# Two cross-attention layers with expert-routed feed-forward stages between and after them

A Trainium2 kernel in raw Bass, and a series of changes to it. Each change is traced through the code, then its result is given.

One `nc.Block` holds a program for each of five engines, and each program runs `attend_0`, then `feed_forward_0`, then `attend_1`; counting semaphores order the engines. `attend_0` handles pairs of batches in `written_out`, normalises rows, attends over 77 keys, and routes each row to one of eight experts by scattering it into `sorted_x`. `feed_forward_0` runs the shared feed-forward on chunks of four batches and then walks `NTILE` = 39 tiles of sorted rows, loading expert weights by a runtime index and scattering results into `routed`. `attend_1` runs 32 batches through `pipeline`, which interleaves lagged stages with two buffers each. There a padding term is added to the scores on the Tensor engine from `padR`, and a softmax, a projection and a per-row choice among `T` = 8 maps follow.

## The inputs

The reference program's inputs, by name, type and shape:

~~~text
x: float32 [32, 128, 128]
ctx_1024: float32 [32, 77, 128]
mask_BxSxS2_ik1: int32 [32, 128, 77]
mask_BxS2_bf0: bool [32, 77]
g_xattn: float32 [2]
g_ffn: float32 [2]
L0_xattn_Wq: float32 [128, 128]
L0_xattn_bq: float32 [128]
L0_xattn_Wk: float32 [128, 128]
L0_xattn_bk: float32 [128]
L0_xattn_Wv: float32 [128, 128]
L0_xattn_bv: float32 [128]
L0_xattn_ln_gamma: float32 [128]
L0_xattn_ln_beta: float32 [128]
L0_ffn_up: float32 [8, 256, 128]
L0_ffn_gate: float32 [8, 256, 128]
L0_ffn_down: float32 [8, 128, 256]
L0_ffn_router: float32 [8, 128]
L0_ffn_w_up_s: float32 [256, 128]
L0_ffn_w_gate_s: float32 [256, 128]
L0_ffn_w_down_s: float32 [128, 256]
L1_xattn_Wq: float32 [128, 128]
L1_xattn_bq: float32 [128]
L1_xattn_Wk: float32 [128, 128]
L1_xattn_bk: float32 [128]
L1_xattn_Wv: float32 [128, 128]
L1_xattn_bv: float32 [128]
L1_xattn_Wo: float32 [128, 128]
L1_xattn_bo: float32 [128]
L1_xattn_logit_scale: float32 [16]
L1_xattn_bias_table: float32 [257, 16]
L1_ffn_tile_sigs: float32 [8, 128]
L1_ffn_W: float32 [8, 128, 128]
L1_ffn_b: float32 [8, 128]
~~~

## The kernel

This version passes the check below. Parts that the changes do not touch are left out, as marked.

~~~python
from contextlib import ExitStack
import concourse.bass as bass
import numpy as np
from concourse import mybir
F32 = mybir.dt.float32
BF16 = mybir.dt.bfloat16
I32 = mybir.dt.int32
U32 = mybir.dt.uint32
U8 = mybir.dt.uint8
ALU = mybir.AluOpType
ACT = mybir.ActivationFunctionType
AX = mybir.AxisListType
B, S, D = 32, 128, 128
FILLS = 12
SPARE = 128 * FILLS
SK = 77
E, H = 8, 256
HC = H // 128
NH, HD = 16, 8
HG = 4
NCH = NH // HG
T = 8
NTILE = B * S // 128 + E - 1
REGION = B * S + 128
DUMPS = NTILE - B * S // 128
EARLY = 0
LATER = 4
PER_WORD = 4
WORDS = -(-NTILE // PER_WORD)
PAIR = 2
NG = B // PAIR
QB = 8
NQ = B // QB
PIECES = [0, 2, 4, 8, 12, 20, 32]
WA = 2 * D + 8
WB = 3 * D + E
WR = 4 * D + 4
WC = 2 * D + 2 * H + HC * D + T
EPS = 1e-5
NEG = -3.0e38
PADDED = -(2.0 ** 100)
LAST_STATIC = 7
PE_SHARED = {("norm_T", 0): (0, 7), ("sc01", 1): (7, 8), ("norm_T", 1): (8, 9), ("queries", 2): (9, 10), ("T0", 2): (10, 11), ("queries", 3): (11, 12)}
ACT_SHARED = {("norm2", 0): (0, 4), ("xTs", 0): (4, 5), ("qs", 0): (5, 6), ("xTs", 1): (6, 7), ("pe0", 2): (7, 8)}
DVE_SHARED = {("stats2", 0): (0, 4), ("stats2", 1): (4, 5), ("bias0", 2): (5, 7), ("bias2", 2): (7, 8), ("max1", 2): (8, 9), ("sub1", 2): (9, 10), ("max0", 3): (10, 11), ("mix", 4): (11, 12)}
def batches(j):
    first = 2 * j if j < EARLY else B - 2 * LATER + 2 * (j - EARLY)
    return slice(first, first + 2)
# ... lines 49 to 55 left out
C_IDENT = 0
C_TRI = C_IDENT + 128
C_HEAD = C_TRI + 128
C_RANK = C_HEAD + HG
C_SEG = C_RANK + E
C_FIRST = C_SEG + E * (QB + 1)
C_BASE = C_FIRST + E
C_TILE = C_BASE + E
C_ROW = C_TILE + NTILE
C_END = C_ROW + B
def constants():
    c = np.zeros((128, C_END), np.float32)
    p = np.arange(128)
    c[:, C_IDENT:C_TRI] = np.eye(128)
    c[:, C_TRI:C_HEAD] = -(p[:, None] >= p[None, :]).astype(np.float32)
    c[:, C_HEAD:C_RANK] = p[:, None] // HD % HG == np.arange(HG)[None, :]
    c[:, C_RANK:C_SEG] = E - np.arange(E)
    c[:, C_SEG:C_FIRST] = np.arange(E * (QB + 1)) % (QB + 1) != 0
    c[:, C_FIRST:C_BASE] = REGION // 128 * np.arange(E)
    c[:, C_BASE:C_TILE] = REGION * np.arange(E)
    c[:, C_TILE:C_ROW] = 128 * np.arange(NTILE)
    c[:, C_ROW:C_END] = SPARE + 128 * np.arange(B)[None, :] + p[:, None]
    return c
def spare_rows():
    r = np.zeros((FILLS, 128, D + 1), np.float32)
    r[:, :, D] = np.arange(FILLS * 128).reshape(FILLS, 128)
    return r
def wait(eng, sem, value):
    if isinstance(value, int) and value <= 0:
        return
    eng.wait_ge(sem, value)
def apart(eng, started):
    eng.wait_ge(started, 1)
def pipeline(eng, n, stages, ways=2, begin=None):
    first = min(lag for _, lag in stages)
    stages = [(stage, lag - first) for stage, lag in stages]
    span = max(lag for _, lag in stages)
    head = -(-(span + ways) // ways)
    tail = -(-(n + span) // ways)
    def turn(i):
        if begin:
            begin(i)
        for u in range(ways):
            for stage, lag in stages:
                item = ways * i + u - lag
                if isinstance(item, int) and not 0 <= item < n:
                    continue
                stage(item, (u - lag) % ways)
    for i in range(head):
        turn(i)
    with eng.Fori(head, n // ways) as i:
        turn(i)
    for i in range(n // ways, tail):
        turn(i)
def written_out(n, stages):
    first = min(lag for _, lag in stages)
    for turn in range(n + max(lag for _, lag in stages) - first):
        for stage, lag in stages:
            item = turn - (lag - first)
            if 0 <= item < n:
                stage(item)
def landed(eng, sems, item, way):
    eng.wait_ge(sems[way], 16 // len(sems) * (item - way) + 16)
def free(eng, sems, item, way):
    if not (isinstance(item, int) and item < len(sems)):
        eng.wait_ge(sems[way], 16 // len(sems) * (item - way))
def phase(f):
    def run(nc, *rest):
        with ExitStack() as own:
            def sb(name, shape, dt=F32):
                return own.enter_context(nc.sbuf_tensor(name, shape, dt))
            f(nc, sb, *rest)
    return run
def build(nc, a, out):
    with ExitStack() as ctx:
        def sb(name, shape, dt=F32):
            return ctx.enter_context(nc.sbuf_tensor(name, shape, dt))
        def sem(name):
            return ctx.enter_context(nc.semaphore(name))
        def sems(stem, names):
            return {n: sem(f"{stem}_{n}") for n in names.split()}
        banks = ctx.enter_context(nc.psum_tensor("bank", [128, 8, 512], F32))
        bank = [banks[:, i, :] for i in range(8)]
        sorted_x = nc.dram_tensor("sorted_x", (E * REGION + DUMPS * 128, D + 1), F32).ap()
        routed = nc.dram_tensor("routed", (SPARE + B * S, D), F32).ap()
        wide_qk = nc.dram_tensor("wide_qk", (NH, S, SK), F32).ap()
        X = sb("X", [128, B, D])
        XN = sb("XN", [128, B, D + 1])
        XNT = sb("XNT", [128, B, S])
# ... lines 145 to 171 left out
        wv01, wk1, router = wb[:, 0:2 * D], wb[:, 2 * D:3 * D], wb[:, 3 * D:WB]
        rows = sb("rows", [128, WR])
        bv0, gain, shift, bo1 = (rows[:, k * D:(k + 1) * D] for k in range(4))
        gates = rows[:, 4 * D:WR]
        wc = sb("wc", [128, WC])
        wq1, wo1, wgs, wus = wc[:, 0:D], wc[:, D:2 * D], wc[:, 2 * D:2 * D + H], wc[:, 2 * D + H:2 * D + 2 * H]
        wds = wc[:, 2 * D + 2 * H:2 * D + 2 * H + HC * D].rearrange("p (k d) -> p k d", k=HC)
        sgn = wc[:, 2 * D + 2 * H + HC * D:WC]
        wqk = sb("wqk", [128, D])
        centre = sb("centre", [128, 1])
        m0 = sb("m0", [128, 1])
        uq = sb("uq", [128, 1])
        c0 = sb("c0", [128, 1])
        uqB = sb("uqB", [128, 128])
        bv1B = sb("bv1B", [128, 128])
        qscale = sb("qscale", [128, 1])
        qbias = sb("qbias", [128, 1])
        wgu = sb("wgu", [128, E, 2 * H])
        wdn = sb("wdn", [128, E, HC * D])
        w2 = sb("w2", [128, T, D])
        b2 = sb("b2", [T, D])
        biasQ = sb("biasQ", [128, NH, SK])
        padR = sb("padR", [128, B, SK], BF16)
        padRi = sb("padRi", [1, B * SK], U8)
        nmax = sb("nmax", [128, B])
        slot = sb("slot", [128, B], U32)
        tile_experts = sb("tile_experts", [1, WORDS], I32)
        tile_rows = sb("tile_rows", [1, NTILE], I32)
        fill_rows = sb("fill_rows", [1, E], I32)
        QH = [sb(f"QH{u}", [128, E, QB + 1]) for u in range(2)]
        upto = [sb(f"upto{u}", [128, E, QB + 1]) for u in range(2)]
        s_wa, s_wb, s_rows, s_id, s_cst = (sem(f"s_{k}") for k in ("wa", "wb", "rows", "id", "cst"))
        s_late = sem("s_late")
        s_wc = sem("s_wc")
        s_x = [sem(f"s_x{q}") for q in range(len(PIECES) - 1)]
        s_window = sem("s_window")
        s_bias = sem("s_bias")
        s_set = sem("s_set")
        everything(nc, sem, sems, bank, a, out, locals())
@phase
def everything(nc, sb, sem, sems, bank, a, out, m):
# ... lines 213 to 215 left out
    h = attend_0(nc, sb, sem, sems, bank, a, m, f, units)
    with nc.Block() as block:
        @block.sync
        def _(sp):
            h["sp_program"](sp)
            f["sp_program"](sp, h["n_late"])
            g["sp_program"](sp)
        @block.gpsimd
        def _(pool):
            h["pool_program"](pool)
            f["pool_program"](pool, h["scatter"])
            g["pool_program"](pool)
        @block.tensor
        def _(pe):
            h["pe_program"](pe)
            f["pe_program"](pe, h["s"]["wh"])
            g["pe_program"](pe)
        @block.scalar
        def _(act):
            h["act_program"](act)
            f["act_program"](act)
            g["act_program"](act)
        @block.vector
        def _(dve):
            h["dve_program"](dve)
            f["dve_program"](dve, g["clear"], h["n_late"])
            g["dve_program"](dve)
def shared_units(nc, sb, sems, bank, m):
# ... lines 244 to 250 left out
    def gate_up(pe, j, k):
        wait(pe, s["prod"], HC * (j - 1) + k + 1)
        x, into = m["XNT"][:, batches(j), :], bGU(j)[k]
        nc.tensor.matmul(into[:, 0:2 * S], wgs[:, k * 128:k * 128 + 128], x, start=True, stop=True)
        nc.tensor.matmul(into[:, 2 * S:4 * S], wus[:, k * 128:k * 128 + 128], x, start=True, stop=True).then_inc(s["hid"], 1)
    def down(pe, j):
        pe.wait_ge(s["prod"], HC * j + HC)
# ... lines 258 to 263 left out
    def silu(act, j, k):
        act.wait_ge(s["hid"], HC * j + k + 1)
        wait(act, s["prod"], HC * (j - 1) + k + 1)
        nc.scalar.activation(sg[k][:, own], bGU(j)[k][:, 0:2 * S], ACT.Silu).then_inc(s["silu"], 1)
    def product(dve, j, k):
        dve.wait_ge(s["silu"], HC * j + k + 1)
        wait(dve, s["down"], j - 1)
        nc.vector.tensor_tensor(hT[j % 2][k][:, own], sg[k][:, own], bGU(j)[k][:, 2 * S:4 * S], ALU.mult).then_inc(s["prod"], 1)
    def add(dve, j):
        dve.wait_ge(s["down"], j + 1)
        x = X[:, batches(j), :]
        nc.vector.tensor_tensor(x, x, bDN(j)[:, 0:2 * S].rearrange("p (b d) -> p b d", b=2), ALU.add).then_inc(s["add"], 1)
    return locals()
def attend_0(nc, sb, sem, sems, bank, a, m, f, units):
# ... lines 278 to 287 left out
    PK = PAIR * SK
# ... lines 289 to 291 left out
    M = [sb(f"M{u}", [128, PK]) for u in two]
# ... lines 293 to 297 left out
    P = [sb(f"P{u}", [128, PAIR, SK]) for u in two]
    PT = [halves(units["hT"][1][u], 0)[0:SK] for u in two]
# ... lines 300 to 317 left out
    bT, bSC, bPT, bU, bV, bMK, bLG = bank[0], bank[1], bank[2], (bank[3], bank[6]), bank[4], bank[5], bank[7]
    bXT, bT2 = bT[:, 0:PAIR * S], bT[:, PAIR * S:2 * PAIR * S]
    U = [b[:, 0:PAIR * (D + 1)].rearrange("p (b d) -> p b d", b=PAIR) for b in bU]
    SCO, BIAS = bSC[:, 0:PK].rearrange("p (b k) -> p b k", b=PAIR), bMK[:, 2 * PK:3 * PK]
    logit = bLG[:, 0:QB * E].rearrange("p (b e) -> p b e", b=QB)
    place = lambda q: (bLG if q == NQ - 1 else bMK if q == NQ - 2 else bSC)[:, 2 * S:2 * S + E * QB].rearrange("p (e b) -> p e b", e=E)
    s = sems("a", "w0 cen pe0 act0 stat var rs q xT xTs v v0 v1 mkr mk mb sc sm mx ex pT pTs u umv "
                  "iv inv z zg xmv inv1 xn1 xT2 xT2s lg sh cum rk wh slot")
    l_ctx = [sem(f"a_ctx{w}") for w in range(6)]
    l_mask = [sem(f"a_mask{w}") for w in three]
    s_x = m["s_x"]
    pair = lambda g: slice(PAIR * g, PAIR * g + PAIR)
    piece_of = lambda g: next(k for k in range(len(PIECES) - 1) if PAIR * g + PAIR <= PIECES[k + 1])
    spread = lambda t: t.rearrange("p (o d) -> p o d", o=1).to_broadcast([128, PAIR, D])
    late = [
        (m["padRi"][:, :], a["pad"].rearrange("(o n) -> o n", o=1)),
        (sorted_x[E * REGION:E * REGION + 512], a["spare"][E:E + 4].rearrange("t p d -> (t p) d")),
        (sorted_x[E * REGION + 512:E * REGION + DUMPS * 128], a["spare"][E:E + DUMPS - 4].rearrange("t p d -> (t p) d")),
        *[(m["wgu"][:, 2 * k:2 * k + 2, :], a["wgu"][:, 2 * k:2 * k + 2, :]) for k in range(E // 2)],
        *[(m["wdn"][:, 4 * k:4 * k + 4, :], a["wdn"][:, 4 * k:4 * k + 4, :]) for k in range(E // 4)],
        (m["w2"][:, :, :], a["w2"]), (m["b2"][:, :], a["b2"]),
    ]
    n_late = len(late)
    def sp_program(sp):
        def rows(k):
            sp.dma_start(X[:, PIECES[k]:PIECES[k + 1], :],
                         a["x"][PIECES[k]:PIECES[k + 1]].rearrange("b s d -> s b d")).then_inc(s_x[k], 16)
        def load(g):
            wait(sp, s["mkr"], g - 5)
            wait(sp, s["v"], g - 5)
            sp.dma_start(ctxT[g % 6][:, :], a["ctxT"][:, g, :]).then_inc(l_ctx[g % 6], 16)
            wait(sp, s["mb"], g - 2)
            sp.dma_start(mask[g % 3][:, :, :], a["mask"][:, pair(g), :]).then_inc(l_mask[g % 3], 16)
        rows(0)
        load(0)
        rows(1)
        load(1)
        rows(2)
        load(2)
        rows(3)
        load(3)
        rows(4)
# ... lines 360 to 374 left out
    def pe_program(pe):
# ... lines 376 to 380 left out
        nc.tensor.matmul(bMK[:, 0:D], wkT, wqT, start=True, stop=True)
        nc.tensor.matmul(bMK[:, D:D + 1], wqT, cols[:, 1:2], start=True, stop=True).then_inc(s["pe0"], 1)
        pe.wait_ge(m["s_id"], 16)
        pe.wait_ge(s["act0"], 4)
# ... lines 385 to 399 left out
        def keys(g):
# ... lines 401 to 409 left out
            nc.tensor.matmul(BIAS, identb[:, :], mb[g % 2][:, :, :].rearrange("p b k -> p (b k)"),
                             start=False, stop=True).then_inc(s["mkr"], 1)
        def scores(g):
            wait(pe, s["sm"], g)
# ... lines 414 to 440 left out
        def ranked(q):
            pe.wait_ge(s["cum"], q + 1)
            nc.tensor.matmul(place(q), ones[:, :], upto[q % 2][:, :, 1:QB + 1], start=True, stop=False)
            nc.tensor.matmul(place(q), tri, QH[q % 2][:, :, 1:QB + 1], start=False, stop=True).then_inc(s["rk"], 1)
        def ranks(g):
            q, i = divmod(g, QB // PAIR)
# ... lines 447 to 472 left out
        pe.wait_ge(s["cum"], NQ)
        nc.tensor.matmul(bLG[:, 0:E], ones[:, :], upto[(NQ - 1) % 2][:, :, QB], start=True, stop=True).then_inc(f["s_count"], 1)
        ranked(NQ - 1)
    def act_program(act):
# ... lines 477 to 489 left out
        def rows_T(g):
            act.wait_ge(s["xT"], g + 1)
            wait(act, s["sc"], g - 1)
            nc.scalar.activation(xT[g % 2][:, :, :].rearrange("p b s -> p (b s)"), bXT[:, 0:PAIR * S], ACT.Copy).then_inc(s["xTs"], 1)
# ... lines 494 to 501 left out
        def values_1(g):
            act.wait_ge(s["v0"], g + 1)
            src = bV[0:SK, :].rearrange("p (b l d) -> p b l d", b=PAIR, l=2)
            nc.scalar.activation(V1[:, pair(g), :], src[:, :, 1, :], ACT.Copy).then_inc(s["v1"], 1)
# ... lines 506 to 512 left out
        def probs_T(g):
            act.wait_ge(s["pT"], g + 1)
            wait(act, s["u"], g - 1)
            nc.scalar.activation(PT[g % 2][:, :, :].rearrange("p b s -> p (b s)"), bPT[0:SK, 0:PAIR * S], ACT.Copy).then_inc(s["pTs"], 1)
# ... lines 517 to 534 left out
        def unit(j):
            if j < EARLY:
                for k in range(HC):
                    units["silu"](act, j, k)
        written_out(NG, [(unit, 19), (values_1, 3), (norm1, 6), (probs_T, 3), (keys, 0), (normed, 4), (exps, 2), (rows_T, 0), (norm1_T, 6)])
    def dve_program(dve):
# ... lines 541 to 543 left out
        dve.wait_ge(s["cen"], 1)
        nc.vector.tensor_scalar(bv1B[:, :], ones[:, :], cols[:, 0:1], None, ALU.mult).then_inc(s["cen"], 1)
        nc.vector.tensor_reduce(centre[:, :], wqT, AX.X, ALU.add).then_inc(s["cen"], 1)
        dve.wait_ge(s["cen"], 3)
        nc.vector.tensor_scalar(centre[:, :], centre[:, :], -1.0 / D, None, ALU.mult).then_inc(s["cen"], 1)
        dve.wait_ge(s["cen"], 4)
        nc.vector.tensor_scalar(wqT, wqT, centre[:, 0:1], None, ALU.add).then_inc(s["cen"], 1)
        step = [0]
        def count(ins):
            step[0] += 1
            ins.then_inc(s["stat"], 1)
        def then(ins):
            count(ins)
            dve.wait_ge(s["stat"], step[0])
# ... lines 558 to 572 left out
        def values_0(g):
# ... lines 574 to 581 left out
            if g == 0:
                dve.wait_ge(s["act0"], 5)
                for t in (gain, shift):
                    nc.vector.tensor_scalar(t, t, tg[:, 0:1], None, ALU.mult).then_inc(s["w0"], 1)
                dve.wait_ge(m["s_cst"], 16)
                nc.vector.tensor_copy(XN[:, :, D:D + 1], cst[:, C_ROW:C_END].rearrange("p (b o) -> p b o", o=1)).then_inc(s["w0"], 1)
                dve.wait_ge(s["w0"], 5)
        def shifted(g):
            dve.wait_ge(s["xT"], g + 1)
            x = X[:, pair(g), :]
            nc.vector.tensor_tensor(x, x, spread(shift), ALU.add).then_inc(s["sh"], 1)
        def masked(g):
# ... lines 594 to 601 left out
            dve.wait_ge(s["sm"], g + 1)
            nc.vector.tensor_reduce(nmax[:, pair(g)], sm[g % 2][:, :, :], AX.X, ALU.max, negate=True).then_inc(s["mx"], 1)
            if g + 2 < NG and piece_of(g + 2) != piece_of(g + 1):
                stats(piece_of(g + 2))
        def attend_stats(g):
            u = g % 2
            dve.wait_ge(s["u"], g + 1)
            wait(dve, s["inv"], g - 1)
            for b in range(PAIR):
                last = nc.vector.bn_stats(st[u][:, b, :], U[u][:, b, 0:D])
            count(last)
            nc.vector.tensor_scalar(es[u][:, :], U[u][:, :, D], EPS ** 0.5, None, ALU.mult)
            apart(dve, started)
            dve.wait_ge(s["stat"], step[0])
            for b in range(PAIR):
                last = nc.vector.bn_aggr(mv[u][:, b, :], st[u][:, b, :])
            last.then_inc(s["umv"], 1)
        def residual(g):
            u = g % 2
            dve.wait_ge(s["z"], g + 1)
            nc.vector.tensor_tensor(z[u][:, :, :], z[u][:, :, :], spread(gain), ALU.mult).then_inc(s["q"], 1)
            dve.wait_ge(s["sh"], g + 1)
            dve.wait_ge(s["q"], 5 + g)
            wait(dve, s["inv1"], g - 1)
            x = X[:, pair(g), :]
            nc.vector.tensor_tensor(x, x, z[u][:, :, :], ALU.add).then_inc(s["zg"], 1)
            apart(dve, started)
            dve.wait_ge(s["zg"], g + 1)
            for b in range(PAIR):
                last = nc.vector.bn_stats(st1[u][:, b, :], X[:, PAIR * g + b, :])
            count(last)
            apart(dve, started)
            dve.wait_ge(s["stat"], step[0])
            for b in range(PAIR):
                last = nc.vector.bn_aggr(mv1[u][:, b, :], st1[u][:, b, :])
            last.then_inc(s["xmv"], 1)
        def route(g):
            q, i = divmod(g, QB // PAIR)
            if i != QB // PAIR - 1:
                return
            own, flat = QH[q % 2], lambda t: t[:, :, :].rearrange("p e b -> p (e b)")
            over = lambda t: t.rearrange("p (b o) -> p b o", o=1).to_broadcast([128, QB, E])
            dve.wait_ge(s["lg"], g + 1)
            then(nc.vector.tensor_reduce(best[:, :], logit, AX.X, ALU.max))
            then(nc.vector.tensor_tensor(cand[:, :, :], logit, over(best[:, :]), ALU.is_equal))
            then(nc.vector.tensor_tensor(cand[:, :, :], cand[:, :, :],
                                         rankrow.rearrange("p (o e) -> p o e", o=1).to_broadcast([128, QB, E]), ALU.mult))
            then(nc.vector.tensor_reduce(best[:, :], cand[:, :, :], AX.X, ALU.max))
            if q == 0:
# ... lines 651 to 666 left out
        def unit(j):
            if j == 0:
                dve.wait_ge(m["s_wc"], 16)
                wds = m["wds"]
                nc.vector.tensor_scalar(wds, wds, tg[:, 2:3], None, ALU.mult).then_inc(f["s_gate"], 1)
            if j < EARLY:
                for k in range(HC):
# ... lines 674 to 677 left out
        dve.wait_ge(s["act0"], 6)
        nc.vector.tensor_scalar(qscale[:, :], qscale[:, :], 4.0, HD ** -0.5, ALU.min, ALU.mult).then_inc(s["cen"], 1)
        dve.wait_ge(s["cen"], 6)
        nc.vector.tensor_tensor(qbias[:, :], cols[:, 2:3], qscale[:, :], ALU.mult)
    def scatter(pool, b):
        pool.wait_ge(s["slot"], b // QB + 1)
        nc.gpsimd.indirect_dma_start(sorted_x, bass.IndirectOffsetOnAxis(ap=slot[:, b:b + 1], axis=0),
                                     XN[:, b, :], None).then_inc(f["s_scat"], 16)
    def pool_program(pool):
        nc.gpsimd.memset(power[:, :], -0.5).then_inc(s["q"], 1)
        nc.gpsimd.memset(minus[:, :], -1.0).then_inc(s["q"], 1)
        nc.gpsimd.memset(m["epsD"][:, :], D * EPS).then_inc(s["q"], 1)
        nc.gpsimd.memset(m["quarter"][:, :], D / 4.0).then_inc(s["q"], 1)
        for u in two:
            nc.gpsimd.memset(V0[u][:, :, D:D + 1], 1.0)
        nc.gpsimd.memset(m["onesb"][:, :], 1.0)
        nc.gpsimd.memset(m["padR"][:, :, :], 0.0)
        step = [0]
        def count(ins):
            step[0] += 1
            ins.then_inc(s["iv"], 1)
        def then(ins):
            count(ins)
            pool.wait_ge(s["iv"], step[0])
        def invert(piece):
            k = slice(PIECES[piece], PIECES[piece + 1])
            var, total, st0 = var0[:, k], sum0[:, k], stats0[:, k, :]
            wide = lambda t: m[t][:, 0:1].to_broadcast([128, PIECES[piece + 1] - PIECES[piece]])
            pool.wait_ge(s["var"], piece + 1)
            count(nc.gpsimd.tensor_tensor(var, st0[:, :, 1], st0[:, :, 4], ALU.subtract))
            then(nc.gpsimd.tensor_tensor(total, st0[:, :, 2], st0[:, :, 5], ALU.add))
            count(nc.gpsimd.tensor_tensor(var, var, var, ALU.mult))
# ... lines 710 to 735 left out
        def moved(g):
            if g >= QB // PAIR:
                scatter(pool, g - QB // PAIR)
        written_out(NG, [(inv_std0, 0), (inv_std1, 1), (moved, 4)])
    return locals()
def feed_forward_0(nc, sb, sem, sems, bank, a, m, units):
# ... lines 742 to 774 left out
    FIRST = EARLY // 2
    NC = B * S // 512 - LATER // 2 - FIRST
    bank_of = [(bank[0], bank[1]), (bank[2], bank[3])]
    bX, bH, bHT, bY = bank[6:8], bank[0:2], bank[2:4], bank[4:6]
    def sp_program(sp, n_late):
        sp.wait_ge(s_fill, 1)
        for k in range(E):
            row = sp.value_load(fill_rows[0:1, k:k + 1], min_val=0, max_val=E * REGION - 128)
            sp.dma_start(sorted_x[bass.ds(row, 128), :], a["spare"][k]).then_inc(s_filled, 16)
        sp.wait_ge(s_filled, 16 * E)
        sp.wait_ge(s_late, 16 * n_late)
        sp.wait_ge(s_table, 1)
        sp.wait_ge(s_scat, 16 * B)
        for t in range(NTILE):
            row = sp.value_load(tile_rows[0:1, t:t + 1], min_val=0, max_val=E * REGION + (DUMPS - 1) * 128)
            wait(sp, e["xT"], t - WAYS + 1)
            wait(sp, e["to"], t - WAYS + 1)
            sp.dma_start(xs[t % WAYS][:, :], sorted_x[bass.ds(row, 128), :]).then_inc(l_x[t % WAYS], 16)
    def pool_program(pool, scatter):
        for b in range(NG - QB // PAIR, B):
            scatter(pool, b)
        for t in range(NTILE):
            pool.wait_ge(e["to"], t + 1)
            pool.wait_ge(e["ys"], t + 1)
            nc.gpsimd.indirect_dma_start(routed, bass.IndirectOffsetOnAxis(ap=to[:, t:t + 1], axis=0),
                                         ys[t % WAYS][:, :], None).then_inc(st_y[t % WAYS], 16)
    def pe_program(pe, s_wh):
        def hidden(c):
            for k in range(HC):
# ... lines 804 to 806 left out
                nc.tensor.matmul(gate[:, :], wgs[:, k * 128:k * 128 + 128], x, start=True, stop=True)
                nc.tensor.matmul(up[:, :], wus[:, k * 128:k * 128 + 128], x, start=True, stop=True).then_inc(s["hid"], 1)
        def down(c):
            u = c % 2
# ... lines 811 to 822 left out
        for c in range(1, NC):
            hidden(c)
            down(c - 1)
            if c == 1:
                pe.wait_ge(s_gate, 3)
                nc.tensor.matmul(bX[0][:, 0:D], bv1B[:, :], wo1, start=True, stop=True).then_inc(s_fold, 1)
        down(NC - 1)
        def rows_T(t):
# ... lines 831 to 843 left out
        def up(t):
            pe.wait_ge(e["xTs"], t + 1)
            wait(pe, e["hid"], t - 1)
            nc.tensor.matmul(bH[t % 2][:, :], xsT[t % 2][:, :], wgu[:, bass.ds(experts[t], 1), :],
                             start=True, stop=True).then_inc(e["h"], 1)
        def hidden_T(t):
            pe.wait_ge(e["hid"], t + 1)
# ... lines 851 to 884 left out
        def rows_T(t):
            act.wait_ge(e["xT"], t + 1)
            wait(act, e["h"], t - 1)
            nc.scalar.activation(xsT[t % 2][:, :], bX[t % 2][:, 0:128], ACT.Copy).then_inc(e["xTs"], 1)
        def silu(t):
            act.wait_ge(e["h"], t + 1)
            wait(act, e["hid"], t - 1)
            nc.scalar.activation(act_g[t % 2][:, :], bH[t % 2][:, 0:H], ACT.Silu).then_inc(e["silu"], 1)
        def hidden_T(t):
            act.wait_ge(e["hT"], t + 1)
            wait(act, e["y"], t - 1)
            nc.scalar.activation(hidT[t % 2][:, :, :].rearrange("p k t -> p (k t)"), bHT[t % 2][:, 0:H], ACT.Copy).then_inc(e["hTs"], 1)
# ... lines 897 to 903 left out
    def dve_program(dve, clear, n_late):
        step = [0]
        def then(ins):
            step[0] += 1
            ins.then_inc(s_step, 1)
            dve.wait_ge(s_step, step[0])
        def gated(t, g):
            nc.vector.tensor_scalar(t, t, tg[:, g:g + 1], None, ALU.mult).then_inc(s_gate, 1)
        def product(c):
            u = c % 2
            for k in range(HC):
                dve.wait_ge(s["silu"], HC * c + k + 1)
                wait(dve, s["down"], c - 1)
                nc.vector.tensor_tensor(hT[u][k][:, :], sg[k][:, :], bank_of[k][1][:, :], ALU.mult).then_inc(s["hT"], 1)
        def add(c):
            dve.wait_ge(s["down"], c + 1)
            x = X[:, 4 * (FIRST + c):4 * (FIRST + c) + 4, :]
            nc.vector.tensor_tensor(x, x, bank[4 + c % 2][:, :].rearrange("p (b d) -> p b d", b=4), ALU.add).then_inc(s["add"], 1)
        count = bank[7][0:1, 0:E]
        dve.wait_ge(s_count, 1)
        nc.vector.tensor_copy(fill_rows[:, :], count).then_inc(s_fill, 1)
        nc.vector.tensor_scalar(bv1B[:, :], ones[:, :], m["cols"][:, 5:6], None, ALU.mult).then_inc(s_gate, 1)
        gated(wo1, 1)
        then(nc.vector.scalar_tensor_tensor(out=padi[:, :], in0=count, scalar=127.0, in1=bases[0:1, :], op0=ALU.add, op1=ALU.subtract))
# ... lines 928 to 934 left out
        then(nc.vector.tensor_tensor(past[:, :, :], tilestart.rearrange("p (t o) -> p t o", o=1).to_broadcast([1, NTILE, E]),
                                     ends[:, :].rearrange("p (o e) -> p o e", o=1).to_broadcast([1, NTILE, E]), ALU.is_ge))
        then(nc.vector.memset(tef[:, :, :], 0.0))
        own = tef[:, :, :].rearrange("p i u -> p (i u)")[:, 0:NTILE]
        then(nc.vector.tensor_reduce(own, past[:, :, :], AX.X, ALU.add))
        then(nc.vector.tensor_scalar(pad[:, :], pad[:, :], -1.0, float(REGION), ALU.mult, ALU.add))
        product(1)
        then(nc.vector.tensor_tensor(past[:, :, :], past[:, :, :],
                                     pad[:, :].rearrange("p (o e) -> p o e", o=1).to_broadcast([1, NTILE, E]), ALU.mult))
        then(nc.vector.tensor_reduce(skip[:, :], past[:, :, :], AX.X, ALU.add))
        then(nc.vector.tensor_tensor(tile_rows[:, :], skip[:, :], tilestart, ALU.add))
        add(0)
        then(nc.vector.tensor_scalar(own, own, float(E - 1), None, ALU.min))
        then(nc.vector.tensor_copy(packed[:, :], tef[:, :, PER_WORD - 1]))
        for u in range(PER_WORD - 2, 0, -1):
            then(nc.vector.scalar_tensor_tensor(out=packed[:, :], in0=packed[:, :], scalar=float(E), in1=tef[:, :, u],
                                                op0=ALU.mult, op1=ALU.add))
        nc.vector.scalar_tensor_tensor(out=tile_experts[:, :], in0=packed[:, :], scalar=float(E), in1=tef[:, :, 0],
                                       op0=ALU.mult, op1=ALU.add).then_inc(s_table, 1)
        product(2)
        dve.wait_ge(s_fold, 1)
        nc.vector.scalar_tensor_tensor(out=bo1, in0=bo1, scalar=tg[:, 1:2], in1=bank[6][:, 0:D], op0=ALU.mult,
                                       op1=ALU.add).then_inc(s_bo, 1)
        add(1)
        gated(w2[:, :, :], 3)
        nc.vector.tensor_scalar(b2[:, :], b2[:, :], tg[0:T, 3:4], None, ALU.mult)
        nc.vector.tensor_scalar(m["padR"][0:1, :, :].rearrange("p b k -> p (b k)"), m["padRi"][:, :], PADDED, None, ALU.mult)
        clear(dve)
        for c in range(3, NC):
            product(c)
            add(c - 1)
        add(NC - 1)
        def place(t):
            dve.wait_ge(l_x[t % WAYS], 16 * (t // WAYS + 1))
            nc.vector.tensor_copy(to[:, t:t + 1], xs[t % WAYS][:, D:D + 1]).then_inc(e["to"], 1)
        def product_e(t):
            dve.wait_ge(e["silu"], t + 1)
            wait(dve, e["hT"], t - 1)
            nc.vector.tensor_tensor(hid[t % 2][:, :], act_g[t % 2][:, :], bH[t % 2][:, H:2 * H], ALU.mult).then_inc(e["hid"], 1)
        def result(t):
            dve.wait_ge(e["y"], t + 1)
            wait(dve, st_y[t % WAYS], 16 * (t // WAYS))
            nc.vector.tensor_copy(ys[t % WAYS][:, :], bY[t % 2][:, 0:D]).then_inc(e["ys"], 1)
# ... lines 978 to 984 left out
def attend_1(nc, sb, sem, sems, bank, out, m, f, units):
# ... lines 986 to 1001 left out
    QT = [sb(f"QT{u}", [128, S]) for u in two]
    KB = [sb(f"KB{u}", [128, HG, SK]) for u in two]
    VP = [sb(f"VP{u}", [SK, NH, 32]) for u in two]
# ... lines 1005 to 1007 left out
    SC = [spent[:, u * NH * SK:(u + 1) * NH * SK].rearrange("p (h k) -> p h k", h=NH) for u in two]
    top = [sb(f"top{u}", [128, NH]) for u in two]
    low = [sb(f"low{u}", [128, NH]) for u in two]
    PT = [sb(f"PRT{u}", [SK, HG * S]) for u in two]
    OS = [sb(f"OS{u}", [128, NCH, S]) for u in two]
    rden = [sb(f"rden{u}", [128, NCH, HG]) for u in two]
    AO = [sb(f"AO{u}", [128, D]) for u in two]
    AOT = [sb(f"AOT{u}", [128, S]) for u in two]
# ... lines 1016 to 1025 left out
    OH = [sb(f"OH{u}", [128, T]) for u in two]
    OHT = [sb(f"OHT{u}", [T, S]) for u in two]
# ... lines 1028 to 1034 left out
    HT = T // 2
    NHF = 2
    HH = NH // NHF
# ... lines 1038 to 1042 left out
    N = NCH
    def pe_program(pe):
        pe.wait_ge(s["set"], 1)
        pe.wait_ge(f["e"]["ys"], NTILE)
        def shared(place):
            def stage(b, u):
                for n in range(*(PE_SHARED.get((place, b), (0, 0)) if isinstance(b, int) else (0, 0))):
                    j, part = piece(n)
                    if part < HC:
                        units["gate_up"](pe, EARLY + j, part)
                    else:
                        units["down"](pe, EARLY + j)
            return stage
        def norm_T(b, u):
            pe.wait_ge(s["xn2"], b + 1)
            wait(pe, s["qs"], b)
            nc.tensor.transpose(bA[:, 0:128], xn2[u][:, :], ident).then_inc(s["xT"], 1)
        def queries(b, u):
            pe.wait_ge(s["xTs"], b + 1)
            nc.tensor.matmul(bA[:, 0:128], wq1[:, :], xn2T[u][:, :], start=True, stop=True).then_inc(s["q"], 1)
        def scores(half):
            def stage(b, u):
                if half == 0:
                    pe.wait_ge(s["qs"], b + 1)
                    pe.wait_ge(s["kb"], b + 1)
                wait(pe, s["sb"], NHF * b + half)
                for i in two:
                    nc.tensor.matmul(bS[i][:, 0:HG * SK], onesb[:, :],
                                     padR[:, bass.ds(b, 1), :].to_broadcast([128, HG, SK]), start=True, stop=False)
                for i in two:
                    rows = slice(32 * (2 * half + i), 32 * (2 * half + i) + 32)
                    nc.tensor.matmul(bS[i][:, 0:HG * SK], QT[u][rows, :], KB[u][rows, :, :],
                                     start=False, stop=True).then_inc(s["sc"], 1)
            return stage
        def probs_T(c):
            def stage(b, u):
                pe.wait_ge(s["ex" if c * HG < HH else "su"], b + 1)
                wait(pe, s["pTs"], N * b + c - 1)
                for j in range(HG):
                    last = nc.tensor.transpose(bP[c % 2][0:SK, j * 128:j * 128 + 128], SC[u][:, c * HG + j, :], ident)
                last.then_inc(s["pT"], 1)
            return stage
        def weigh(c):
            def stage(b, u):
                pe.wait_ge(s["pTs"], N * b + c + 1)
                if c == 0:
                    pe.wait_ge(s["vp"], b + 1)
                    wait(pe, s["os"], b)
                    if isinstance(b, int) and b == 0:
                        pe.wait_ge(h["prod"], 2 * (EARLY + LATER) - 1)
                for j in range(HG):
                    last = nc.tensor.matmul(bO[32 * j:32 * j + 32, c * 128:c * 128 + 128], VP[u][:, c * HG + j, :],
                                            PT[c % 2][:, j * 128:j * 128 + 128], start=True, stop=True)
                last.then_inc(s["pv"], 1)
            return stage
# ... lines 1098 to 1105 left out
        def mixed_T(b, u):
            pe.wait_ge(s["ao"], b + 1)
            nc.tensor.transpose(bB[:, 0:128], AO[u][:, :], ident).then_inc(s["aT"], 1)
        def project(b, u):
            pe.wait_ge(s["aTs"], b + 1)
            nc.tensor.matmul(bB[:, 0:128], AOT[u][:, :], wo1[:, :], start=True, stop=True).then_inc(s["y"], 1)
        def norm3_T(b, u):
            pe.wait_ge(s["xn3"], b + 1)
# ... lines 1114 to 1117 left out
        def signature(b, u):
            pe.wait_ge(s["zTs"], b + 1)
            nc.tensor.matmul(bF[:, 0:T], xn3T[u][:, :], sgn[:, :], start=True, stop=True).then_inc(s["sg"], 1)
        def maps(k):
            def stage(b, u):
                if k == 0:
                    pe.wait_ge(s["hTs"], b + 1)
                else:
                    pe.wait_ge(s["pk"], 2 * b + 1)
                nc.tensor.matmul(bF[:, :], xn3T[u][:, :], w2[:, k * HT:(k + 1) * HT, :], start=True, stop=True).then_inc(s["f"], 1)
            return stage
        def choice_T(b, u):
            pe.wait_ge(s["oh"], b + 1)
            nc.tensor.transpose(bF[0:T, 0:128], OH[u][:, :], ident).then_inc(s["hT"], 1)
        def picked_bias(b, u):
            pe.wait_ge(s["pk"], 2 * b + 2)
            nc.tensor.matmul(bF[:, 0:128], OHT[u][:, :], b2[:, :], start=True, stop=True).then_inc(s["fb"], 1)
        pipeline(pe, B, [
            (signature, 5), (weigh(0), 3), (probs_T(2), 3), (weigh(1), 3), (probs_T(3), 3), (choice_T, 5),
# ... lines 1137 to 1140 left out
    def act_program(act):
        def shared(place):
            def stage(b, u):
                for n in range(*(ACT_SHARED.get((place, b), (0, 0)) if isinstance(b, int) else (0, 0))):
                    j, k = divmod(n, HC)
                    units["silu"](act, EARLY + j, k)
            return stage
        def norm_T(b, u):
            act.wait_ge(s["xT"], b + 1)
            wait(act, s["q"], b - 1)
            nc.scalar.activation(xn2T[u][:, :], bA[:, 0:128], ACT.Copy).then_inc(s["xTs"], 1)
# ... lines 1152 to 1157 left out
            def stage(b, u):
                act.wait_ge(s["lo"], 1 * b + h + 1)
                for head in range(h * HH, (h + 1) * HH):
                    last = nc.scalar.activation(SC[u][:, head, :], SC[u][:, head, :], ACT.Exp, bias=low[u][:, head:head + 1])
                last.then_inc(s["ex"], 1)
            return stage
        def probs_T(c):
            def stage(b, u):
                act.wait_ge(s["pT"], N * b + c + 1)
                wait(act, s["pv"], N * b + c - 1)
                nc.scalar.activation(PT[c % 2][:, :], bP[c % 2][0:SK, :], ACT.Copy if c * HG < HH else ACT.Exp).then_inc(s["pTs"], 1)
            return stage
        def norm2(b, u):
# ... lines 1171 to 1199 left out
    def clear(dve):
        for u in two:
            nc.vector.memset(VP[u][:, :, :], 0.0).then_inc(s["clear"], 1)
        dve.wait_ge(s["clear"], 2)
        for u in two:
            last = nc.vector.memset(VP[u][:, :, HD:HD + 1], 1.0)
        last.then_inc(s["set"], 1)
        nc.vector.tensor_scalar(dead[:, :], nmax[:, :], 4.0, 0.0, ALU.mult, ALU.mult).then_inc(s["clear"], 1)
        dve.wait_ge(s["clear"], 3)
    def dve_program(dve):
        dve.wait_ge(m["s_bias"], 16)
        def shared(place):
            def stage(b, u):
                for n in range(*(DVE_SHARED.get((place, b), (0, 0)) if isinstance(b, int) else (0, 0))):
                    j, part = piece(n)
                    if part < HC:
                        units["product"](dve, EARLY + j, part)
                    else:
                        units["add"](dve, EARLY + j)
# ... lines 1219 to 1227 left out
        def bias(h):
            def stage(b, u):
                dve.wait_ge(s["sc"], N * b + 2 * h + 2)
                if h == 0:
                    wait(dve, s["pT"], N * (b - 1))
                k = slice(h * HH, (h + 1) * HH)
                half = lambda t: t.rearrange("p (c h) k -> p c (h k)", c=2)
                nc.vector.tensor_tensor(half(SC[u][:, k, :]), bSS, half(biasQ[:, k, :]), ALU.add).then_inc(s["sb"], 1)
            return stage
        def maxima(h):
            def stage(b, u):
                dve.wait_ge(s["sb"], NHF * b + h + 1)
                k = slice(h * HH, (h + 1) * HH)
                nc.vector.tensor_reduce(top[u][:, k], SC[u][:, k, :], AX.X, ALU.max).then_inc(s["mx"], 1)
            return stage
        def lower(h):
            def stage(b, u):
                dve.wait_ge(s["mx"], NHF * b + h + 1)
                k = slice(h * HH, (h + 1) * HH)
                nc.vector.tensor_scalar(low[u][:, k], top[u][:, k], -1.0, None, ALU.mult).then_inc(s["lo"], 1)
            return stage
        def subtract(h):
            def stage(b, u):
                dve.wait_ge(s["mx"], NHF * b + h + 1)
                k = slice(h * HH, (h + 1) * HH)
                nc.vector.tensor_tensor(SC[u][:, k, :], SC[u][:, k, :],
                                        top[u][:, k].rearrange("p (h o) -> p h o", o=1).to_broadcast([128, HH, SK]),
                                        ALU.subtract).then_inc(s["su"], 1)
# ... lines 1256 to 1277 left out
        def choose(b, u):
# ... lines 1279 to 1288 left out
            dve.wait_ge(s["am"], n + 3)
            nc.vector.tensor_scalar(OH[u][:, :], t[:, 1, :], t[:, 2, 0:1], None, ALU.is_equal).then_inc(s["oh"], 1)
        def pick(k):
            def stage(b, u):
                dve.wait_ge(s["f"], 2 * b + k + 1)
                dve.wait_ge(s["oh"], b + 1)
                wait(dve, s["s4"], 3 * (b - 2) + 1)
                nc.vector.tensor_tensor(picked[u][:, k * HT:(k + 1) * HT, :],
                                        bF[:, :].rearrange("p (t d) -> p t d", t=HT),
                                        OH[u][:, k * HT:(k + 1) * HT].rearrange("p (t o) -> p t o", o=1).to_broadcast([128, HT, D]),
                                        ALU.mult).then_inc(s["pk"], 1)
# ... lines 1300 to 1310 left out
    def pool_program(pool):
# ... lines 1312 to 1319 left out
        def values(b, u):
            wait(pool, s["pv"], N * (b - 1))
            nc.gpsimd.tensor_copy(VP[u][:, :, 0:HD],
                                  V1[:, bass.ds(b, 1), :].rearrange("k o (h d) -> k (o h) d", h=NH)).then_inc(s["vp"], 1)
        def stream(b, u):
            wait(pool, s["xn2"], b - 1)
# ... lines 1326 to 1329 left out
            one = lambda t: t[u][:, :].rearrange("p (o d) -> p o d", o=1)
            nc.gpsimd.tensor_tensor(one(x2), X[:, bass.ds(b, 1), :], one(y), ALU.add).then_inc(s["x2"], 1)
        def with_bias(b, u):
            pool.wait_ge(s["x2"], b + 1)
# ... lines 1334 to 1337 left out
            def stage(b, u):
                pool.wait_ge(s[ready], b + 1)
                wait(pool, s[used], b - 1)
                nc.gpsimd.tensor_tensor(ve[u][:, :], mv[u][:, 1:2], eps[:, :], ALU.add).then_inc(s[mid], 1)
                nc.gpsimd.tensor_tensor(nm[u][:, :], mv[u][:, 0:1], minus[:, :], ALU.mult).then_inc(s[mid], 1)
                pool.wait_ge(s[mid], 3 * b + 2)
                nc.gpsimd.tensor_tensor(r[u][:, :], ve[u][:, :], power[:, 0:1], ALU.pow).then_inc(s[mid], 1)
                pool.wait_ge(s[mid], 3 * b + 3)
                nc.gpsimd.tensor_tensor(nb[u][:, :], nm[u][:, :], r[u][:, :], ALU.mult).then_inc(s[shift], 1)
# ... lines 1347 to 1362 left out
    def sp_program(sp):
# ... lines 1364 to 1369 left out
        def store(b, u):
            sp.wait_ge(s["res"], b + 1)
            sp.dma_start(out[bass.ds(b, 1)].rearrange("o s d -> (o s) d"), res[u][:, :]).then_inc(st_o[u], 16)
        pipeline(sp, B, [(load, 0), (store, 8)])
        for u in two:
            sp.wait_ge(st_o[u], 8 * B)
    return locals()
def kernel(**inputs):
    import concourse.bacc as _bacc
    from concourse.bass_utils import run_bass_kernel_spmd as _run
    def i(name):
        return np.asarray(inputs[name])
    def columns(*vectors):
        return np.stack([v if v is not None else np.zeros(D, np.float32) for v in vectors], axis=1)
# ... lines 1384 to 1406 left out
    for name, v in arrays.items():
        feed[f"in_{name}"] = np.ascontiguousarray(v)
        aps[name] = nc.dram_tensor(f"in_{name}", v.shape, mybir.dt.from_np(v.dtype), kind="ExternalInput").ap()
    out = nc.dram_tensor("out_0", (B, S, D), F32, kind="ExternalOutput").ap()
# ... lines 1411 to 1413 left out
~~~

## The check

Each version is built for the chip and then run in the instruction-level simulator with its race detector on. The run must end, and the outputs must be finite and agree with the reference within bounds. A version can fail by a data race (a PSUM bank conflict among them), a semaphore race, a deadlock, NaN or inf, wrong values, a read of memory that it has not written, or a refusal by the build. The simulator fills memory that was never written with NaN and refuses most reads of bytes that still belong to an earlier tile.

## Change 1, to the kernel above

~~~diff
--- before.py
+++ after.py
@@ -86,27 +86,19 @@
     eng.wait_ge(sem, value)
 def apart(eng, started):
     eng.wait_ge(started, 1)
-def pipeline(eng, n, stages, ways=2, begin=None):
+def pipeline(eng, n, stages, ways=2, begin=None, drain={}):
     first = min(lag for _, lag in stages)
     stages = [(stage, lag - first) for stage, lag in stages]
     span = max(lag for _, lag in stages)
-    head = -(-(span + ways) // ways)
-    tail = -(-(n + span) // ways)
-    def turn(i):
+    turns = -(-(n + span) // ways)
+    for i in range(turns):
         if begin:
             begin(i)
         for u in range(ways):
             for stage, lag in stages:
                 item = ways * i + u - lag
-                if isinstance(item, int) and not 0 <= item < n:
-                    continue
-                stage(item, (u - lag) % ways)
-    for i in range(head):
-        turn(i)
-    with eng.Fori(head, n // ways) as i:
-        turn(i)
-    for i in range(n // ways, tail):
-        turn(i)
+                if 0 <= item < n:
+                    stage(item, (u - lag) % ways)
 def written_out(n, stages):
     first = min(lag for _, lag in stages)
     for turn in range(n + max(lag for _, lag in stages) - first):
@@ -192,7 +184,7 @@
         b2 = sb("b2", [T, D])
         biasQ = sb("biasQ", [128, NH, SK])
         padR = sb("padR", [128, B, SK], BF16)
-        padRi = sb("padRi", [1, B * SK], U8)
+        padRi = sb("padRi", [128, B * SK], U8)
         nmax = sb("nmax", [128, B])
         slot = sb("slot", [128, B], U32)
         tile_experts = sb("tile_experts", [1, WORDS], I32)
@@ -330,7 +322,7 @@
     piece_of = lambda g: next(k for k in range(len(PIECES) - 1) if PAIR * g + PAIR <= PIECES[k + 1])
     spread = lambda t: t.rearrange("p (o d) -> p o d", o=1).to_broadcast([128, PAIR, D])
     late = [
-        (m["padRi"][:, :], a["pad"].rearrange("(o n) -> o n", o=1)),
+        (m["padRi"][:, :], a["pad"].rearrange("(o n) -> o n", o=1).to_broadcast([128, B * SK])),
         (sorted_x[E * REGION:E * REGION + 512], a["spare"][E:E + 4].rearrange("t p d -> (t p) d")),
         (sorted_x[E * REGION + 512:E * REGION + DUMPS * 128], a["spare"][E:E + DUMPS - 4].rearrange("t p d -> (t p) d")),
         *[(m["wgu"][:, 2 * k:2 * k + 2, :], a["wgu"][:, 2 * k:2 * k + 2, :]) for k in range(E // 2)],
@@ -690,8 +682,7 @@
         nc.gpsimd.memset(m["quarter"][:, :], D / 4.0).then_inc(s["q"], 1)
         for u in two:
             nc.gpsimd.memset(V0[u][:, :, D:D + 1], 1.0)
-        nc.gpsimd.memset(m["onesb"][:, :], 1.0)
-        nc.gpsimd.memset(m["padR"][:, :, :], 0.0)
+        nc.gpsimd.memset(m["onesb"][:, :], 1.0 / 32)
         step = [0]
         def count(ins):
             step[0] += 1
@@ -958,7 +949,7 @@
         add(1)
         gated(w2[:, :, :], 3)
         nc.vector.tensor_scalar(b2[:, :], b2[:, :], tg[0:T, 3:4], None, ALU.mult)
-        nc.vector.tensor_scalar(m["padR"][0:1, :, :].rearrange("p b k -> p (b k)"), m["padRi"][:, :], PADDED, None, ALU.mult)
+        nc.vector.tensor_scalar(m["padR"][:, :, :].rearrange("p b k -> p (b k)"), m["padRi"][:, :], PADDED, None, ALU.mult)
         clear(dve)
         for c in range(3, NC):
             product(c)
@@ -1067,8 +1058,9 @@
                     pe.wait_ge(s["kb"], b + 1)
                 wait(pe, s["sb"], NHF * b + half)
                 for i in two:
-                    nc.tensor.matmul(bS[i][:, 0:HG * SK], onesb[:, :],
-                                     padR[:, bass.ds(b, 1), :].to_broadcast([128, HG, SK]), start=True, stop=False)
+                    rows = slice(32 * (2 * half + i), 32 * (2 * half + i) + 32)
+                    nc.tensor.matmul(bS[i][:, 0:HG * SK], onesb[rows, :],
+                                     padR[rows, b:b + 1, :].to_broadcast([32, HG, SK]), start=True, stop=False)
                 for i in two:
                     rows = slice(32 * (2 * half + i), 32 * (2 * half + i) + 32)
                     nc.tensor.matmul(bS[i][:, 0:HG * SK], QT[u][rows, :], KB[u][rows, :, :],
~~~

The change makes `pipeline` a fully unrolled Python loop, loads `padRi` on 128 partitions, fills all of `padR` from it without the memset, and has `scores` sum 32 rows against `onesb` at 1/32. Two things are to be checked: whether every stage keeps its waits and work when `pipeline` passes only integers, and whether `padR` is written on all rows that `scores` reads and sums to `PADDED`.

`turns = -(-(n + span) // ways)` equals the old `tail`, and every turn of the old `Fori` had `0 <= item < n` for all its stages. The new loop visits the same turns, stages and items in the same order. `wait` skips only values at or below 0, which any semaphore already meets. `shared` looks up `(place, b)`: each key of the three tables comes up once, and any other `b` gets the empty range `(0, 0)`. So every stage keeps its waits and work.

`padRi` now has 128 partitions, its load still fills one entry of `late`, and the Vector multiply by `PADDED` writes all 128 partitions of `padR`. Four memsets in `clear` follow it, the last raising `s["set"]`. The VectorE page of the Trainium skill lists a pipeline flush after every op and says one intervening op ends the stale-read window. PE waits for `s["set"]` at 1 and for `f["e"]["ys"]` at 39, which counts Vector copies issued later still.

The slices start at 0, 32, 64 and 96. Each sums 32 × 1/32 × -2^100 = -2^100, which is exactly `PADDED`.

Verdict: it passes the check.

Result: the version passed the check.

## Change 2, to the kernel above

~~~diff
--- before.py
+++ after.py
@@ -690,8 +690,7 @@
         nc.gpsimd.memset(m["quarter"][:, :], D / 4.0).then_inc(s["q"], 1)
         for u in two:
             nc.gpsimd.memset(V0[u][:, :, D:D + 1], 1.0)
-        nc.gpsimd.memset(m["onesb"][:, :], 1.0)
-        nc.gpsimd.memset(m["padR"][:, :, :], 0.0)
+        nc.gpsimd.memset(m["onesb"][:, :], 1.0 / 32)
         step = [0]
         def count(ins):
             step[0] += 1
~~~

The change fills `onesb` with 1/32 instead of 1 and removes the Pool memset that zeroed `padR`, leaving the rest as it was. Two things are to be checked: whether every partition of `padR` that the matmul in `scores` reads has been written by then, and whether `onesb` times the `padR` rows summed there gives a padded key a large enough negative term.

With the memset gone, the printed writer of `padR` is the Vector `tensor_scalar` on `m["padR"][0:1, :, :]`. Its input `padRi` is `[1, B * SK]`, so only partition 0 is filled. The reader in `scores` is `padR[:, bass.ds(b, 1), :].to_broadcast([128, HG, SK])`, contracted with `onesb[:, :]` over all 128 partitions. The PE waits ahead of it can only order writes that exist, and partitions 1 to 127 have none. The first padding matmul, at `b` = 0 and `half` = 0, therefore reads 127 unwritten partitions of `padR`.

The size of the term is not at fault. Row 0 alone would give a padded key 1/32 × -2^100 = -2^95, far below any ordinary score, and `onesb` is written on every partition. The 127 other products come from memory that nothing set, so they enter every column of the sum for padded and unpadded keys alike. On a chip the stale bytes there would enter the scores too.

Verdict: it reads memory that it has not written, or goes out of bounds.

Result: the version read memory that it had not written, or went out of bounds.

~~~text
RuntimeError: Attempt to read data for sbuf tensor padR (id: 43) accessed memory that's partially uninitialized
~~~

## Change 3, on top of change 1

~~~diff
--- before.py
+++ after.py
@@ -86,7 +86,7 @@
     eng.wait_ge(sem, value)
 def apart(eng, started):
     eng.wait_ge(started, 1)
-def pipeline(eng, n, stages, ways=2, begin=None, drain={}):
+def pipeline(eng, n, stages, ways=2, begin=None):
     first = min(lag for _, lag in stages)
     stages = [(stage, lag - first) for stage, lag in stages]
     span = max(lag for _, lag in stages)
@@ -1058,9 +1058,8 @@
                     pe.wait_ge(s["kb"], b + 1)
                 wait(pe, s["sb"], NHF * b + half)
                 for i in two:
-                    rows = slice(32 * (2 * half + i), 32 * (2 * half + i) + 32)
-                    nc.tensor.matmul(bS[i][:, 0:HG * SK], onesb[rows, :],
-                                     padR[rows, b:b + 1, :].to_broadcast([32, HG, SK]), start=True, stop=False)
+                    nc.tensor.matmul(bS[i][:, 0:HG * SK], onesb[:, :],
+                                     padR[:, bass.ds(b, 1), :].to_broadcast([128, HG, SK]), start=True, stop=False)
                 for i in two:
                     rows = slice(32 * (2 * half + i), 32 * (2 * half + i) + 32)
                     nc.tensor.matmul(bS[i][:, 0:HG * SK], QT[u][rows, :], KB[u][rows, :, :],
~~~

The change drops the `drain` parameter from `pipeline` and has the padding matmul in `scores` contract all 128 rows of `onesb` and `padR` rather than 32. Two things are to be checked: whether the term that 128 rows at 1/32 give a padded key leaves the softmax within bounds, and whether all 128 rows of `padR` are written before `scores` reads them.

`onesb` holds 1/32 on 128 partitions, and `padR` holds the pad flag times `PADDED`, the same on every partition. Contracting 128 rows gives a flagged key 128 × 1/32 × -2^100 = -2^102, and an unflagged key 0. Each product is a power of two, so the sum is exact, and fp32 holds it far inside its range. `bias` adds `biasQ`, `maxima` takes the row maximum, and in a row with an unflagged key the exponential of a flagged key's difference is 0, as it would be at -2^100. The weights of the other keys do not change.

The Vector `tensor_scalar` writes `m["padR"][:, :, :]` on 128 partitions from a 128-partition `padRi`. Four memsets of `clear` come behind it, with `s["set"]` on the last, and PE waits for `s["set"]` at 1 and for `f["e"]["ys"]` at 39 before any stage. So all 128 rows are written.

The broadcast to `[128, HG, SK]` keeps the 128 partitions of `padR[:, ...]`. The output is 4 × 77 = 308 fp32 columns, inside one bank of 512, and the 32-row matmul accumulates onto it with `start=False`.

Verdict: it passes the check.

Result: the version passed the check.

## Change 4, on top of change 1

~~~diff
--- before.py
+++ after.py
@@ -86,7 +86,7 @@
     eng.wait_ge(sem, value)
 def apart(eng, started):
     eng.wait_ge(started, 1)
-def pipeline(eng, n, stages, ways=2, begin=None, drain={}):
+def pipeline(eng, n, stages, ways=2, begin=None):
     first = min(lag for _, lag in stages)
     stages = [(stage, lag - first) for stage, lag in stages]
     span = max(lag for _, lag in stages)
@@ -613,7 +613,7 @@
             dve.wait_ge(s["z"], g + 1)
             nc.vector.tensor_tensor(z[u][:, :, :], z[u][:, :, :], spread(gain), ALU.mult).then_inc(s["q"], 1)
             dve.wait_ge(s["sh"], g + 1)
-            dve.wait_ge(s["q"], 5 + g)
+            dve.wait_ge(s["q"], 6 + g)
             wait(dve, s["inv1"], g - 1)
             x = X[:, pair(g), :]
             nc.vector.tensor_tensor(x, x, z[u][:, :, :], ALU.add).then_inc(s["zg"], 1)
@@ -682,7 +682,10 @@
         nc.gpsimd.memset(m["quarter"][:, :], D / 4.0).then_inc(s["q"], 1)
         for u in two:
             nc.gpsimd.memset(V0[u][:, :, D:D + 1], 1.0)
-        nc.gpsimd.memset(m["onesb"][:, :], 1.0 / 32)
+        nc.gpsimd.memset(m["onesb"][:, :], 0.0).then_inc(s["q"], 1)
+        pool.wait_ge(s["q"], 5)
+        for first in range(0, 128, 32):
+            nc.gpsimd.memset(m["onesb"][first:first + 1, :], 1.0)
         step = [0]
         def count(ins):
             step[0] += 1
~~~

The change drops `drain`, zeroes `onesb` with an increment of `s["q"]`, waits for 5, sets rows 0, 32, 64 and 96 to 1.0, and makes `residual` wait for `6 + g`. Two things are to be checked: whether the counts of `s["q"]` match every wait on it, and whether each 32-row slice of `onesb` is complete before `scores` reads it and yields `PADDED` once.

Five Pool memsets now raise `s["q"]`: `power`, `minus`, `epsD`, `quarter` and the zeroing of `onesb`. `pool.wait_ge(s["q"], 5)` is met by the Pool engine's own work, and `residual(g)` can count 5 + `g` + 1 = 6 + `g`. Both printed waits can be met.

In value, rows 0, 32, 64 and 96 at 1.0 among zeros give each 32-row slice `PADDED` once. The four row memsets carry no increment, however. A one-partition Pool instruction puts its only channel on Q7 core 0, even when it starts at partition 32. Behind them, `invert` issues `nc.gpsimd.tensor_tensor(var, ...)` over 128 partitions, where core 2 writes partitions 32 to 47. The wait printed between them is on `s["var"]`, which no row memset raises.

The Trainium skill's GPSIMD reference says consecutive Pool instructions are no barrier between cores. Core 2 can begin the subtract while core 0 still writes row 32 of `onesb`. Two cores then write the same 16 partitions at once, which is a race on the chip as well.

Verdict: it fails with a data race.

Result: the version failed with a data race.

~~~text
RaceCondition: Serialization hazard (Pool instruction with Q7 core 0 writing SBUF partitions 32-47 then Pool instruction with Q7 core 2 writing SBUF partitions 32-47): the earlier instruction is Pool instruction #13 and engine Pool is only synchronized with Pool instructions through #11 when the current instruction issues; two Q7 cores both reading, or both writing, the same 16 SBUF partitions at the same time can corrupt data and hang the Pool engine (seen on trn2 hardware). Make the Pool engine wait for the earlier instruction's completion before it issues the current one.
Earlier instruction:
I-1014 :  PL Memset out=[dt.bfloat16@onesb_set+4096:[[128, 1], [1, 128]]] mode=Const constant=16256 
Current instruction:
[cut]
~~~

## Change 5, on top of change 1

~~~diff
--- before.py
+++ after.py
@@ -86,7 +86,7 @@
     eng.wait_ge(sem, value)
 def apart(eng, started):
     eng.wait_ge(started, 1)
-def pipeline(eng, n, stages, ways=2, begin=None, drain={}):
+def pipeline(eng, n, stages, ways=2, begin=None):
     first = min(lag for _, lag in stages)
     stages = [(stage, lag - first) for stage, lag in stages]
     span = max(lag for _, lag in stages)
@@ -682,7 +682,8 @@
         nc.gpsimd.memset(m["quarter"][:, :], D / 4.0).then_inc(s["q"], 1)
         for u in two:
             nc.gpsimd.memset(V0[u][:, :, D:D + 1], 1.0)
-        nc.gpsimd.memset(m["onesb"][:, :], 1.0 / 32)
+        nc.gpsimd.memset(m["onesb"][:, :], 1.0)
+        nc.gpsimd.memset(m["padR"][:, :, :], 0.0)
         step = [0]
         def count(ins):
             step[0] += 1
~~~

The change drops the `drain` parameter from `pipeline`, fills `onesb` with 1.0 instead of 1/32, and restores the Pool memset of `padR` to zero. Two things are to be checked: whether the sum of 32 `PADDED` rows in `scores`, added to `biasQ`, stays finite and leaves the softmax within bounds, and whether the memset of `padR` is ordered before the Vector engine's write of it.

`onesb` is 1.0 and each row of `padR` holds `PADDED` = -2^100 for a flagged key. `scores` contracts 32 rows, so the term is 32 × -2^100 = -2^105, exact and finite in fp32, and 0 for other keys. Adding `biasQ` leaves it finite. After the row maximum is taken off, the exponential of a flagged key is 0 in a row with an unflagged key, and the PE transposes of the differences carry finite numbers only.

The memset of `padR` is issued in the Pool program of `attend_0` ahead of the stages `inv_std0` and `inv_std1`. The Vector write stands in `feed_forward_0`, behind `h["dve_program"](dve)`. There `attend_stats(15)` and `residual(15)` wait for `s["inv"]` and `s["inv1"]` at 14, which by their names count those Pool stages, whose bodies are left out. By the Trainium skill's GPSIMD reference an instruction completes when all eight cores are done, and a core starts its share after finishing its share of the one before. The memset has landed on all 128 partitions by then. The Vector write then covers the whole of `padR`, and PE reads it after `s["set"]`.

Verdict: it passes the check.

Result: the version passed the check.
